# A change to a kernel

A Trainium2 kernel in Tile for eight cores. Each change is traced through the code before it is run; then its result is given, and at the end why.

## The inputs

From the reference program:

~~~python
kernel_name = 'mk_flamingo_gated_d1_seqx_r4_ca9f71'
~~~

The reference program's inputs, by name, type and shape, before any split over the cores:

~~~text
x: bfloat16 [4, 512, 256]
ctx_512: bfloat16 [4, 1601, 128]
g_xattn: bfloat16 [1]
g_ffn: bfloat16 [1]
L0_xattn_Wk: bfloat16 [256, 256]
L0_xattn_bk: bfloat16 [256]
L0_xattn_Wq: bfloat16 [256, 256]
L0_xattn_bq: bfloat16 [256]
L0_xattn_Wv: bfloat16 [256, 256]
L0_xattn_bv: bfloat16 [256]
L0_xattn_Wck: bfloat16 [128, 256]
L0_xattn_bck: bfloat16 [256]
L0_xattn_Wcq: bfloat16 [256, 256]
L0_xattn_bcq: bfloat16 [256]
L0_xattn_Wcv: bfloat16 [128, 256]
L0_xattn_bcv: bfloat16 [256]
L0_xattn_Wp: bfloat16 [256, 256]
L0_xattn_bp: bfloat16 [256]
L0_ffn_sg: bfloat16 [704, 256]
L0_ffn_su: bfloat16 [704, 256]
L0_ffn_sd: bfloat16 [256, 704]
L0_ffn_rg: bfloat16 [7, 704, 256]
L0_ffn_ru: bfloat16 [7, 704, 256]
L0_ffn_rd: bfloat16 [7, 256, 704]
L0_ffn_wr: bfloat16 [7, 256]
L0_ffn_rb: bfloat16 [7]
~~~

## The kernel

This version passes the check below.

~~~python
from concourse import mybir
import concourse.bass as bass
from concourse.masks import make_identity
from concourse.kernels.custom_comms.mesh import tile_mesh_allgather_device
BF = mybir.dt.bfloat16
F32 = mybir.dt.float32
F16 = mybir.dt.float16
U32 = mybir.dt.uint32
I32 = mybir.dt.int32
AF = mybir.ActivationFunctionType
OP = mybir.AluOpType
PSUM = bass.MemoryType.PSUM
T = 512
C = 256
CC = 128
S = 1601
NCH = 13
SP = NCH * 128
NEG = -1.0e30
S_LOW, S_HIGH = 1.0e-25, 1.0e30
I = 704
E = 7
EPS = 1e-5
WIDE = 272
MOFF = [0, 128, 256, 384, 512, 576]
def input_shard_spec():
    b = ("core_a", "core_b")
    return {"x": (b, None, None), "ctx_512": (b, None, None)}
def kernel(tc, ins, outs):
    nc = tc.nc
    v, sc, gp, te, sy = nc.vector, nc.scalar, nc.gpsimd, nc.tensor, nc.sync
    x = ins["x"][0]
    ctx = ins["ctx_512"][0]
    W = {k[9:]: a[:] for k, a in ins.items() if k.startswith("L0_xattn_")}
    Fw = {k[7:]: a[:] for k, a in ins.items() if k.startswith("L0_ffn_")}
    out = outs[0][:]
    par_v = nc.vector.partition_id() % 2
    import contextlib
    with contextlib.ExitStack() as st:
        def pool(name, bufs, space=None):
            kw = {"space": space} if space else {}
            return st.enter_context(tc.tile_pool(name=name, bufs=bufs, **kw))
        cp = pool("const", 1)
        wp = pool("work", 2)
        pp = pool("probs", 4)
        hp = pool("hid", 4)
        psS = pool("psS", 2, PSUM)
        psV = pool("psV", 1, PSUM)
        psG = pool("psG", 2, PSUM)
        psD = pool("psD", 1, PSUM)
        def ct(shape, dt, name):
            return cp.tile(shape, dt, name=name)
        flow = []
        def run(gen):
            for _ in gen:
                pass
        made = {}
        def once(shape, dt, name):
            if name not in made:
                made[name] = ct(shape, dt, name)
            return made[name]
        xp = ct([128, 2, 2, C], BF, "xp")
        sy.dma_start(out=xp[:], in_=x.rearrange("(a p two) c -> p a two c", two=2, p=128))
        ctxT = ct([128, 1, SP], BF, "ctxT")
        sy.dma_start(out=ctxT[:, :, 0:1600], in_=ctx[0:1600, :], transpose=True)
        v.memset(ctxT[:, :, 1600:SP], 0.0)
        sy.dma_start(out=ctxT[:, 0, 1600:1601], in_=ctx[1600:1601, :].rearrange("a c -> c a"))
        xa = ct([128, 4, C], BF, "xa")
        sy.dma_start(out=xa[:], in_=x.rearrange("(a p) c -> p a c", p=128))
        def load_w(eng, name, k):
            t = ct([128, k, C], BF, "w_" + name)
            eng.dma_start(out=t[:], in_=W[name].rearrange("(k p) o -> p k o", p=128))
            return t
        bcol = ct([128, 4, 2], BF, "bcol")
        def load_b(eng, i, n):
            eng.dma_start(out=bcol[:, i, :], in_=W[n].rearrange("(k p) -> p k", p=128))
        Wck = load_w(sc, "Wck", 1)
        Wcq = load_w(sc, "Wcq", 2)
        load_b(sc, 0, "bcq")
        Wcv = load_w(sc, "Wcv", 1)
        Wk = load_w(sy, "Wk", 2)
        Wv = load_w(sy, "Wv", 2)
        Wq = load_w(sy, "Wq", 2)
        Wp = load_w(sy, "Wp", 2)
        brow = ct([128, C], BF, "brow")
        gts = ct([128, 2], BF, "gts")
        rbb = ct([128, E], BF, "rbb")
        wr = ct([128, C], BF, "wr")
        identf = ct([128, 128], F32, "identf")
        ident = ct([128, 128], F16, "ident")
        half = ct([128, 4], F32, "halfc")
        hm = ct([128, 8, 1], F16, "hm")
        hmf = ct([128, 8], F32, "hmf")
        m2 = ct([128, 2, 64], BF, "m2")
        mask = ct([128, 1, 64], BF, "mask")
        Vc = ct([128, NCH, 16, 17], F16, "Vc")
        Vs = ct([128, 4, 16, 17], F16, "Vs")
        pz = ct([128, 8, 128], BF, "pz")
        bcolf = ct([128, 4, 2], F32, "bcolf")
        xo = ct([128, 2, C], BF, "xo")
        ho = ct([128, 2, C], F16, "ho")
        hoT = ct([128, 2, 256], F16, "hoT")
        KcT = ct([128, 2, SP], F16, "KcT")
        Qc = ct([128, 2, 2, 8, 128], F16, "Qc")
        Qs = ct([128, 2, 2, 8, 128], F16, "Qs")
        gT, uT, dT = [], [], []
        for e in range(E + 1):
            g_s = Fw["sg"] if e == 0 else Fw["rg"][e - 1]
            u_s = Fw["su"] if e == 0 else Fw["ru"][e - 1]
            d_s = Fw["sd"] if e == 0 else Fw["rd"][e - 1]
            g = ct([128, 2, I], BF, f"gT{e}")
            u = ct([128, 2, I], BF, f"uT{e}")
            d = ct([128, 5, C], BF, f"dT{e}")
            sy.dma_start(out=g[:], in_=g_s, transpose=True)
            sy.dma_start(out=u[:], in_=u_s, transpose=True)
            sy.dma_start(out=d[:, 0:5, :], in_=d_s[:, 0:640], transpose=True)
            if e == 0:
                dlast = ct([128, E + 1, C], BF, "dlast")
                sy.dma_start(out=dlast[:, 0:1, :], in_=d_s[:, 576:704], transpose=True)
            if e == 1:
                sy.dma_start(out=dlast[:, 1:E + 1, :].rearrange("p e c -> p (e c)").unsqueeze(1),
                             in_=Fw["rd"].rearrange("e c i -> (e c) i")[:, 576:704], transpose=True)
            gT.append(g)
            uT.append(u)
            dT.append(d)
        def rstd_of(var, n):
            r = wp.tile([128, n], F32, name="rstd")
            ve = wp.tile([128, n], F32, name="ve")
            v.tensor_scalar(ve[:], var, EPS, None, OP.add)
            gp.tensor_tensor(r[:], ve[:], half[:, 0:n], OP.pow)
            return r
        def stats(mv, i, src):
            bs = wp.tile([128, 6], F32, name="bs")
            v.bn_stats(bs[:], src)
            v.bn_aggr(mv[:, i, :], bs[:])
        def centre(dst, src, i, mv, r):
            v.tensor_scalar(dst[:, i, :], src[:, i, :], mv[:, i, 0:1], r[:, i:i + 1],
                            OP.subtract, OP.mult)
        def mask_heads(eng, Q, g, a, qb, h0, h1):
            n = h1 - h0
            return eng.tensor_tensor(Q[:, g, a, h0:h1], qb[:, a:a + 1, :].to_broadcast([128, n, 128]),
                              hm[:, h0:h1].to_broadcast([128, n, 128]), OP.mult)
        deferred = []
        def queries(Q, Wx, bi, g):
            ps = psG.tile([128, 512], F32, name="psq", tag="gu")
            for k in range(2):
                te.matmul(ps[:, 0:256], lhsT=Wx[:, k, 128 * g:128 * g + 128], rhs=hoT[:, k, :],
                          start=(k == 0), stop=(k == 1))
            qb = ct([128, 2, 128], F16, f"qb{bi}{g}")
            v.tensor_scalar(qb[:, 0], ps[:, 0:128], bcolf[:, bi, g:g + 1], None, OP.add)
            mask_heads(v, Q, g, 0, qb, 0, 4)
            if Q is Qc and g == 0:
                mask_heads(v, Q, g, 0, qb, 4, 6)
                for h in range(6, 8):
                    sc.activation(Q[:, g, 0, h, :], ps[:, 0:128], AF.Identity, scale=hmf[:, h:h + 1],
                                  bias=bhm[:, h:h + 1])
            else:
                mask_heads(gp, Q, g, 0, qb, 4, 8)
            v.tensor_scalar(qb[:, 1], ps[:, 128:256], bcolf[:, bi, g:g + 1], None, OP.add)
            deferred.append((Q, g, qb))
        def value_pair(j, eng):
            ps = psG.tile([128, 512], F32, name="psv", tag="gu")
            n = min(2, NCH - j)
            for i in range(n):
                te.matmul(ps[:, 256 * i:256 * i + 256], lhsT=ctxT[:, 0, 128 * (j + i):128 * (j + i) + 128],
                          rhs=Wcv[:, 0, :], start=True, stop=True)
            r = 65 if j == 12 else 128
            src = ps[0:r, 0:256 * n].rearrange("p (j h d) -> p (j h) d", j=n, h=16)
            dst = Vc[0:r, j:j + n, :, 0:16].rearrange("p j h d -> p (j h) d")
            if eng is sc:
                sc.copy(dst, src)
            else:
                eng.tensor_copy(dst, src)
        ET = mybir.EngineType
        by_hand = tc.manual_schedule(engines={ET.DVE, ET.PE, ET.Pool, ET.Activation})
        by_hand.__enter__()
        make_identity(nc, identf[:])
        gp.memset(hmf[:], 1.0)
        gp.affine_select(out=hmf[:], in_=hmf[:], compare_op=OP.is_ge, fill=0.0, base=0,
                         pattern=[[-16, 8]], channel_multiplier=1)
        gp.affine_select(out=hmf[:], in_=hmf[:], compare_op=OP.is_ge, fill=0.0, base=15,
                         pattern=[[16, 8]], channel_multiplier=-1)
        v.memset(half[:], -0.5)
        v.memset(m2[:], 1.0)
        gp.affine_select(out=m2[:], in_=m2[:], compare_op=OP.is_ge, fill=0.0, base=0,
                         pattern=[[1, 2], [2, 64]], channel_multiplier=-1)
        v.memset(Vc[:, 0:12, :, 16:17], 1.0)
        v.memset(Vc[:, 12, :, :], 0.0)
        v.memset(Vc[0:65, 12, :, 16:17], 1.0)
        v.memset(Vs[:, :, :, 16:17], 1.0)
        v.tensor_copy(ident[:], identf[:])
        v.tensor_copy(hm[:, :, 0], hmf[:])
        v.memset(pz[:], 0.0)
        gp.memset(wr[:], 0.0)
        for i, n in enumerate(("bq", "bv", "bcv")):
            load_b(gp, 1 + i, n)
        def cross_keys0(j):
            ps = psS.tile([128, 1024], F32, name="psk0", tag="s")
            n = min(1024, SP - j)
            for i in range(0, n, 512):
                w = min(512, n - i)
                te.matmul(ps[:, i:i + w], lhsT=Wck[:, 0, 0:128],
                          rhs=ctxT[:, 0, j + i:j + i + w], start=True, stop=True)
            sc.copy(KcT[:, 0, j:j + n], ps[:, 0:n])
        cross_keys0(0)
        cross_keys0(1024)
        mvo = ct([128, 2, 2], F32, "mvo")
        for i in range(2):
            stats(mvo, i, xp[:, i, bass.ds(par_v, 1), :].rearrange("p o c -> p (o c)"))
        ro = rstd_of(mvo[:, :, 1], 2)
        v.tensor_copy(xo[:].unsqueeze(2), xp[:, :, bass.ds(par_v, 1), :])
        v.tensor_copy(bcolf[:, 0:1], bcol[:, 0:1])
        bhm = ct([128, 8], F32, "bhm")
        v.tensor_scalar(bhm[:], hmf[:], bcolf[:, 0, 0:1], None, OP.mult)
        gp.dma_start(out=brow[:], in_=W["bp"].partition_broadcast(128))
        gp.dma_start(out=gts[:, 0:1], in_=ins["g_xattn"][:].partition_broadcast(128))
        gp.dma_start(out=gts[:, 1:2], in_=ins["g_ffn"][:].partition_broadcast(128))
        gp.dma_start(out=rbb[:], in_=Fw["rb"].partition_broadcast(128))
        gp.dma_start(out=wr[0:E, :], in_=Fw["wr"])
        for i in range(2):
            centre(ho, xo, i, mvo, ro)
        value_pair(0, sc)
        pts = [psD.tile([128, 1024], F16, name="pt0", tag="d"), psV.tile([128, 1024], F16, name="pt1", tag="pv")]
        for i in range(2):
            for k in range(2):
                te.transpose(pts[k][:, 128 * i:128 * i + 128], ho[:, i, 128 * k:128 * k + 128], ident[:])
        mva = ct([128, 4, 2], F32, "mva")
        for k in range(2):
            v.tensor_copy(hoT[:, k, :], pts[k][:, 0:256])
        queries(Qc, Wcq, 0, 0)
        value_pair(2, sc)
        for i in range(4):
            stats(mva, i, xa[:, i, :])
        ra = rstd_of(mva[:, :, 1], 4)
        v.tensor_copy(mask[:], m2[:, bass.ds(par_v, 1), :])
        mk = ct([128, 2, 128], BF, "mk")
        identb = ct([128, 128], BF, "identb")
        ones = ct([128, 128], BF, "ones")
        iota8 = ct([128, 8], F32, "iota8")
        KsT = ct([128, 2, 512], F16, "KsT")
        haT = ct([128, 2, 512], F16, "haT")
        tg = ct([128, 2], F32, "tg")
        tgq = ct([128, 1], F32, "tgq")
        tgh = ct([128, 1], F32, "tgh")
        xb = ct([128, 2, C], F32, "xb")
        wrT = ct([128, 2, 8], F32, "wrT")
        def self_keys(g):
            ps = psG.tile([128, 512], F32, name="psks", tag="gu")
            for k in range(2):
                te.matmul(ps[:], lhsT=Wk[:, k, 128 * g:128 * g + 128], rhs=haT[:, k, :],
                          start=(k == 0), stop=(k == 1))
            v.tensor_copy(KsT[:, g, :], ps[:])
        def keys1(j, eng):
            ps = psG.tile([128, 512], F32, name="psk1", tag="gu")
            w = min(512, SP - j)
            te.matmul(ps[:, 0:w], lhsT=Wck[:, 0, 128:256], rhs=ctxT[:, 0, j:j + w], start=True, stop=True)
            eng.tensor_copy(KcT[:, 1, j:j + w], ps[:, 0:w])
        def setup():
            ha = ct([128, 4, C], F16, "ha")
            value_pair(4, v)
            yield
            for i in range(4):
                centre(ha, xa, i, mva, ra)
            value_pair(6, v)
            yield
            v.tensor_copy(bcolf[:, 1:4], bcol[:, 1:4])
            value_pair(8, v)
            yield
            for k in range(2):
                pt = psG.tile([128, 1024], F16, name="pt", tag="gu")
                for i in range(4):
                    te.transpose(pt[:, 128 * i:128 * i + 128], ha[:, i, 128 * k:128 * k + 128], ident[:])
                v.tensor_copy(haT[:, k, :], pt[:, 0:512])
                yield
            queries(Qs, Wq, 1, 0)
            yield
            self_keys(0)
            yield
            value_pair(10, v)
            yield
            value_pair(12, v)
            yield
            for j in range(4):
                ps = psG.tile([128, 512], F32, name="psvs", tag="gu")
                for k in range(2):
                    te.matmul(ps[:, 0:256], lhsT=haT[:, k, 128 * j:128 * j + 128], rhs=Wv[:, k, :],
                              start=(k == 0), stop=(k == 1))
                v.tensor_copy(Vs[:, j, :, 0:16], ps[:, 0:256].rearrange("p (h d) -> p h d", h=16))
                if j % 2:
                    yield
            keys1(0, v)
            yield
            queries(Qc, Wcq, 0, 1)
            yield
            keys1(512, v)
            yield
            queries(Qs, Wq, 1, 1)
            yield
            keys1(1024, v)
            yield
            keys1(1536, v)
            self_keys(1)
            yield
            for Q, g, qb in deferred:
                mask_heads(gp, Q, g, 1, qb, 0, 8)
            v.memset(ones[:], 1.0)
            v.memset(mk[:, 0, 64:128], 0.0)
            v.memset(mk[:, 1, 0:64], NEG)
            v.tensor_scalar(mk[:, 0, 0:64], mask[:, 0, :], 1.0, -NEG, OP.subtract, OP.mult)
            v.tensor_copy(mk[:, 1, 64:128], mk[:, 0, 0:64])
            v.tensor_copy(identb[:], identf[:])
            gp.iota(iota8[:], pattern=[[1, 8]], base=0, channel_multiplier=0,
                    allow_small_or_imprecise_dtypes=True)
            sc.activation(tg[:], gts[:], AF.Tanh)
            v.tensor_scalar(tgq[:], tg[:, 1:2], 0.25, None, OP.mult)
            v.tensor_scalar(tgh[:], tg[:, 1:2], 0.5, None, OP.mult)
            bvs = ct([128, 2, 1], F16, "bvs")
            v.tensor_tensor(bvs[:], bcolf[:, 2, :].unsqueeze(2), bcolf[:, 3, :].unsqueeze(2), OP.add)
            bvr = ct([128, 2, 128], F16, "bvr")
            v.tensor_copy(bvr[:], bvs[:].to_broadcast([128, 2, 128]))
            wrf = ct([128, C], F32, "wrf")
            v.tensor_copy(wrf[:], wr[:])
            yield
            yield
            psb = psD.tile([128, 512], F32, name="psb", tag="d")
            for k in range(2):
                te.matmul(psb[:, 0:256], lhsT=bvr[:, k, :], rhs=Wp[:, k, :], start=(k == 0), stop=(k == 1))
            bpf = ct([128, C], F32, "bpf")
            v.tensor_tensor(bpf[:], psb[:, 0:256], brow[:], OP.add)
            for a in range(2):
                v.scalar_tensor_tensor(xb[:, a, :], bpf[:], tg[:, 0:1], xo[:, a, :], OP.mult, OP.add)
            v.memset(dlast[0:64], 0.0)
            yield
            pt = psD.tile([128, 512], F32, name="ptw", tag="d")
            for k in range(2):
                te.transpose(pt[:, 128 * k:128 * k + 128], wrf[:, 128 * k:128 * k + 128], identf[:])
            v.tensor_copy(wrT[:], pt[:, 0:256].rearrange("p (k t) -> p k t", k=2)[:, :, 0:8])
        def attention(between, finish):
            todo = []
            for a in range(2):
                for g in range(2):
                    blocks = [(0, j) for j in range(NCH)]
                    blocks[11:11] = [(1, j) for j in range(2 * a + 2)]
                    todo += [(a, g, s, j, i == 0, i == len(blocks) - 1) for i, (s, j) in enumerate(blocks)]
            fifo = []
            pvs = {}
            oks = {}
            yTs = {0: [], 1: []}
            for n in range(len(todo) + 2):
                if n < len(todo):
                    a, g, s, j, _, _ = todo[n]
                    K, Q = (KcT, Qc) if s == 0 else (KsT, Qs)
                    part = s == 1 and j == 2 * a + 1
                    diag = s == 1 and j >= 2 * a
                    ps = psS.tile([128, 1024], F32, name="pss", tag="s")
                    if part:
                        te.matmul(ps[:, 0:512], lhsT=K[:, g, 128 * j:128 * j + 128],
                                  rhs=Q[:, g, a, :, 64:128], start=True, stop=True)
                        P = pz
                        sc.activation(P[:, :, 64:128], ps[:, 0:512].rearrange("p (h q) -> p h q", h=8),
                                      AF.Exp, scale=0.25)
                        v.tensor_tensor(P[:, :, 64:128], P[:, :, 64:128], mask[:].to_broadcast([128, 8, 64]), OP.mult)
                    else:
                        for i in range(2):
                            te.matmul(ps[:, 512 * i:512 * i + 512], lhsT=K[:, g, 128 * j:128 * j + 128],
                                      rhs=Q[:, g, a, 4 * i:4 * i + 4, :], start=True, stop=True)
                        P = pp.tile([128, 8, 128], BF, name="P")
                        sc.activation(P[:], ps[:].rearrange("p (h q) -> p h q", h=8), AF.Exp, scale=0.25)
                        if diag:
                            v.tensor_tensor(P[:, :, 0:64], P[:, :, 0:64], mask[:].to_broadcast([128, 8, 64]), OP.mult)
                    fifo.append(P)
                if n >= 2:
                    a, g, s, j, first, last = todo[n - 2]
                    V = Vc if s == 0 else Vs
                    P = fifo.pop(0)
                    if first:
                        pvs[g] = psV.tile([128, 512], F32, name="pv", tag="pv")
                    pvv = pvs[g][:, 0:272].rearrange("p (s h d) -> p s h d", s=2, h=8)
                    for h in range(8):
                        te.matmul(pvv[:, s, h, :], lhsT=P[:, h, :], rhs=V[:, j, 8 * g + h, :],
                                  start=(first and h == 0), stop=(last and h == 7), skip_group_check=True)
                    if last:
                        rc = wp.tile([128, 2, 8, 1], F32, name="rc")
                        v.reciprocal(rc[:], pvv[:, :, :, 16:17])
                        end = a == 1 and g == 1
                        tr = normalise(a, g, pvv, rc, yTs[a], *((psV, "pv", sc) if end else ()))
                        next(tr)
                        sums = wp.tile([128, 2, 8, 1], F32, name="sums")
                        v.tensor_copy(sums[:], pvv[:, :, :, 16:17])
                        if g == 0:
                            oks[a] = wp.tile([128, 2], F32, name="ok")
                        sm = wp.tile([128, 2, 8, 1], F32, name="sm")
                        v.tensor_scalar(sm[:], sums[:], S_LOW, None, OP.is_gt)
                        v.scalar_tensor_tensor(sm[:], sums[:], S_HIGH, sm[:], OP.is_lt, OP.mult)
                        v.tensor_reduce(oks[a][:, g:g + 1], sm[:].rearrange("p s h o -> p (s h o)"),
                                        mybir.AxisListType.X, OP.min)
                        flow.append(tr)
                        if g == 1:
                            flow.append(finish(a, yTs[a], oks[a]))
                if n < len(todo) + 1:
                    between(n)
        def flag_of(a, ok):
            okb = wp.tile([128, 2], BF, name="okb")
            v.tensor_copy(okb[:], ok[:])
            ps = psG.tile([128, 512], F32, name="psok", tag="gu")
            te.matmul(ps[:, 0:2], lhsT=ones[:], rhs=okb[:], start=True, stop=True)
            bad = ct([128, 2], I32, f"bad{a}")
            v.tensor_scalar(bad[:], ps[:, 0:2], 127.5, None, OP.is_lt)
            v.tensor_tensor(bad[:, 0:1], bad[:, 0:1], bad[:, 1:2], OP.max)
            return bad
        def normalise(a, g, pvv, rc, yT, pool=psD, tag="d", eng=None):
                yt = wp.tile([128, 2, 8, 16], F32, name="yt")
                v.tensor_tensor(yt[:], pvv[:, :, :, 0:16], rc[:].to_broadcast([128, 2, 8, 16]), OP.mult)
                y = wp.tile([128, 8, 16], F16, name="y")
                v.tensor_tensor(y[:], yt[:, 0], yt[:, 1], OP.add)
                yield
                yield
                pt = pool.tile([128, 1024], F16, name="pty", tag=tag)
                te.transpose(pt[:, 0:128], y[:].rearrange("p h d -> p (h d)"), ident[:])
                if len(yT) == g:
                    yT.append(ct([128, 128], F16, f"yT{a}{g}"))
                if eng is sc:
                    sc.copy(yT[g][:], pt[:, 0:128])
                    yield
                else:
                    v.tensor_copy(yT[g][:], pt[:, 0:128])
        def safe_attention(a, yT):
            nself = 128 * (2 * a + 2)
            mb_ = wp.tile([128, 2, 512], F32, name="mb")
            gp.memset(mb_[:], 0.0)
            gp.affine_select(out=mb_[:], in_=mb_[:], compare_op=OP.is_ge, fill=NEG, base=256 * a,
                             pattern=[[1, 2], [-1, 512]], channel_multiplier=2)
            mq = wp.tile([128, 1, 512], F32, name="mq")
            v.tensor_copy(mq[:], mb_[:, bass.ds(par_v, 1), :])
            for g in range(2):
                mx = wp.tile([128, 2, 8, 4], F32, name="mx")
                v.memset(mx[:], 3.0 * NEG)
                for h in range(8):
                    for c, j in enumerate(range(0, 1600, 512)):
                        n = min(512, S - j)
                        ps = psG.tile([128, 512], F32, name="psm", tag="gu")
                        te.matmul(ps[:, 0:n], lhsT=Qc[:, g, a, h, :], rhs=KcT[:, g, j:j + n], start=True, stop=True)
                        v.tensor_reduce(mx[:, 0, h, c:c + 1], ps[:, 0:n], mybir.AxisListType.X, OP.max)
                    ps = psG.tile([128, 512], F32, name="psm", tag="gu")
                    te.matmul(ps[:, 0:nself], lhsT=Qs[:, g, a, h, :], rhs=KsT[:, g, 0:nself], start=True, stop=True)
                    ms = wp.tile([128, 512], F32, name="ms")
                    v.tensor_tensor(ms[:, 0:nself], ps[:, 0:nself], mq[:, 0, 0:nself], OP.add)
                    v.tensor_reduce(mx[:, 1, h, 0:1], ms[:, 0:nself], mybir.AxisListType.X, OP.max)
                m = wp.tile([128, 2, 8], F32, name="m")
                v.tensor_reduce(m[:], mx[:], mybir.AxisListType.X, OP.max)
                md = wp.tile([128, 2, 8, 128], BF, name="md")
                for s in range(2):
                    for h in range(8):
                        v.tensor_scalar(md[:, s, h, :], ident[:], m[:, s, h:h + 1], -1.0, OP.mult, OP.mult)
                pv = psD.tile([128, 512], F32, name="pvs", tag="d")
                pvv = pv[:, 0:272].rearrange("p (s h d) -> p s h d", s=2, h=8)
                blocks = [(0, j) for j in range(NCH)] + [(1, j) for j in range(2 * a + 2)]
                for bi, (s, j) in enumerate(blocks):
                    K, V, Q = (KcT, Vc, Qc) if s == 0 else (KsT, Vs, Qs)
                    diag = s == 1 and j >= 2 * a
                    ps = psS.tile([128, 1024], F32, name="pss", tag="s")
                    for i in range(2):
                        o = ps[:, 512 * i:512 * i + 512]
                        te.matmul(o, lhsT=K[:, g, 128 * j:128 * j + 128], rhs=Q[:, g, a, 4 * i:4 * i + 4, :],
                                  start=True, stop=False)
                        te.matmul(o, lhsT=ones[:], rhs=md[:, s, 4 * i:4 * i + 4, :], start=False, stop=not diag)
                        if diag:
                            d = j - 2 * a
                            te.matmul(o, lhsT=identb[:], rhs=mk[:, d:d + 1, :].to_broadcast([128, 4, 128]),
                                      start=False, stop=True)
                    P = pp.tile([128, 8, 128], BF, name="P")
                    sc.activation(P[:], ps[:].rearrange("p (h q) -> p h q", h=8), AF.Exp, scale=0.25)
                    for h in range(8):
                        te.matmul(pvv[:, s, h, :], lhsT=P[:, h, :], rhs=V[:, j, 8 * g + h, :],
                                  start=(bi == 0 and h == 0), stop=(bi == len(blocks) - 1 and h == 7),
                                  skip_group_check=True)
                rc = wp.tile([128, 2, 8, 1], F32, name="rc")
                v.reciprocal(rc[:], pvv[:, :, :, 16:17])
                run(normalise(a, g, pvv, rc, yT, psG, "gu"))
        res = [ct([128, WIDE], BF, "res0"), ct([128, C], BF, "res1")]
        def post(a, yT, st, pool=psD, tag="d"):
            ps = pool.tile([128, 512], F32, name="psp", tag=tag)
            for k in range(2):
                te.matmul(ps[:, 0:256], lhsT=yT[k][:], rhs=Wp[:, k, :], start=(k == 0), stop=(k == 1))
            acc = once([128, 1, C], F32, f"acc{a}")
            v.scalar_tensor_tensor(acc[:, 0, :], ps[:, 0:256], tg[:, 0:1], xb[:, a, :], OP.mult, OP.add)
            mv = wp.tile([128, 2], F32, name="mv")
            bs = wp.tile([128, 6], F32, name="bs")
            v.bn_stats(bs[:], acc[:, 0, :])
            v.bn_aggr(mv[:], bs[:])
            r = rstd_of(mv[:, 1:2], 1)
            h2 = wp.tile([128, C], F16, name="h2")
            v.tensor_scalar(h2[:], acc[:, 0, :], mv[:, 0:1], r[:], OP.subtract, OP.mult)
            yield
            yield
            yield
            if pool is psV:
                yield
            pt = pool.tile([128, 1024], F16, name="pth", tag=tag)
            for k in range(2):
                te.transpose(pt[:, 128 * k:128 * k + 128], h2[:, 128 * k:128 * k + 128], ident[:])
            h2T = once([128, 2, 128], F16, f"h2T{a}")
            src = pt[:, 0:256].rearrange("p (k t) -> p k t", k=2)
            if pool is psV:
                sc.copy(h2T[:], src)
            else:
                v.tensor_copy(h2T[:], src)
            st.update(acc=acc, h2T=h2T, mv=mv, r=r)
            yield
        def route(a, st, gate, pool=psD, tag="d"):
            acc, mv, r = st["acc"], st["mv"], st["r"]
            h2 = wp.tile([128, C], F32, name="h2f")
            v.tensor_scalar(h2[:], acc[:, 0, :], mv[:, 0:1], r[:], OP.subtract, OP.mult)
            yield
            pt = pool.tile([128, 512], F32, name="ptf", tag=tag)
            for k in range(2):
                te.transpose(pt[:, 128 * k:128 * k + 128], h2[:, 128 * k:128 * k + 128], identf[:])
            h2Tf = wp.tile([128, 2, 128], F32, name="h2Tf")
            v.tensor_copy(h2Tf[:], pt[:, 0:256].rearrange("p (k t) -> p k t", k=2))
            yield
            ps = pool.tile([128, 512], F32, name="psl", tag=tag)
            for k in range(2):
                te.matmul(ps[:, 0:8], lhsT=h2Tf[:, k, :], rhs=wrT[:, k, :], start=(k == 0), stop=(k == 1))
            lg = wp.tile([128, 8], F32, name="lg")
            v.memset(lg[:, 7:8], -3.0e38)
            v.tensor_tensor(lg[:, 0:E], ps[:, 0:E], rbb[:], OP.add)
            top = wp.tile([128, 8], F32, name="top")
            v.max(top[:], lg[:])
            ix = wp.tile([128, 8], U32, name="ix")
            v.max_index(ix[:], top[:], lg[:])
            ixf = wp.tile([128, 2], F32, name="ixf")
            v.tensor_copy(ixf[:], ix[:, 0:2])
            dl = wp.tile([128, 1], F32, name="dl")
            v.tensor_tensor(dl[:], top[:, 0:1], top[:, 1:2], OP.subtract)
            th = wp.tile([128, 1], F32, name="th")
            sc.activation(th[:], dl[:], AF.Tanh, scale=0.5)
            yield
            w2 = wp.tile([128, 2], F32, name="w2")
            v.tensor_scalar(w2[:, 0:1], th[:], 1.0, gate[:], OP.add, OP.mult)
            v.tensor_scalar(w2[:, 1:2], th[:], -1.0, gate[:], OP.mult, OP.mult)
            v.tensor_tensor(w2[:, 1:2], w2[:, 1:2], gate[:], OP.add)
            o1 = wp.tile([128, 8], F32, name="o1")
            v.tensor_scalar(o1[:], iota8[:], ixf[:, 0:1], w2[:, 0:1], OP.is_equal, OP.mult)
            o2 = wp.tile([128, 8], F32, name="o2")
            v.tensor_scalar(o2[:], iota8[:], ixf[:, 1:2], w2[:, 1:2], OP.is_equal, OP.mult)
            we = once([128, 8], F32, f"we{a}")
            st.update(we=we, routed=v.tensor_tensor(we[:], o1[:], o2[:], OP.add).ins)
            yield
        exps_left = [True]
        def ffn_early(a, acc, h2T, we, routed):
            def down(e, hb):
                dn = psD.tile([128, 512], F32, name="dn", tag="d")
                for m in range(6):
                    te.matmul(dn[:, 0:256], lhsT=hb[:, m, :], rhs=dT[e][:, m, :] if m < 5 else dlast[:, e, :],
                              start=(m == 0), stop=(m == 5))
                w = tgh[:] if e == 0 else we[:, e - 1:e]
                dst = res[a][:, 0:C] if e == E else acc[:, 0, :]
                v.scalar_tensor_tensor(dst, dn[:, 0:256], w, acc[:, 0, :], OP.mult, OP.add)
            prev = None
            for e in range(E + 1):
                hb = hp.tile([128, 6, 128], BF, name="hb")
                for m in range(0, 6, 2):
                    gu = psG.tile([128, 2, 2, 128], F32, name="gu", tag="gu")
                    for q, wt in enumerate((gT[e], uT[e])):
                        for r in range(2):
                            o = MOFF[m + r]
                            for k in range(2):
                                te.matmul(gu[:, q, r, :], lhsT=wt[:, k, o:o + 128], rhs=h2T[:, k, :],
                                          start=(k == 0), stop=(k == 1))
                    t = hp.tile([128, 2, 128], BF, name="t")
                    if exps_left[0]:
                        sc.activation(t[:], gu[:, 0], AF.Tanh, scale=0.5)
                        p = hp.tile([128, 2, 128], BF, name="p")
                        v.scalar_tensor_tensor(p[:], t[:], 1.0, gu[:, 0], OP.add, OP.mult)
                        v.tensor_tensor(hb[:, m:m + 2, :], p[:], gu[:, 1], OP.mult)
                    else:
                        sc.activation(t[:], gu[:, 0], AF.Silu)
                        v.scalar_tensor_tensor(hb[:, m:m + 2, :], t[:], 2.0, gu[:, 1], OP.mult, OP.mult)
                    yield
                    if m == 2 and prev:
                        down(*prev)
                        yield
                prev = (e, hb)
            down(*prev)
            yield
        def ffn_late(a, st):
            acc, h2T = st["acc"], st["h2T"]
            def down(e, hb):
                dn = psD.tile([128, 512], F32, name="dnb", tag="d")
                for m in range(6):
                    te.matmul(dn[:, 0:256], lhsT=hb[:, m, :], rhs=dT[e][:, m, :] if m < 5 else dlast[:, e, :],
                              start=(m == 0), stop=(m == 5))
                    if m == 2:
                        yield
                w = tg[:, 1:2] if e == 0 else st["we"][:, e - 1:e]
                dst = res[a][:, 0:C] if e == E else acc[:, 0, :]
                v.scalar_tensor_tensor(dst, dn[:, 0:256], w, acc[:, 0, :], OP.mult, OP.add)
                yield
            prev = iter(())
            for e in range(E + 1):
                hb = hp.tile([128, 6, 128], BF, name="hb")
                for m in range(0, 6, 3):
                    gu = psS.tile([128, 2, 4, 128], F32, name="gub", tag="s")
                    for q, wt in enumerate((gT[e], uT[e])):
                        for r in range(3):
                            o = MOFF[m + r]
                            for k in range(2):
                                te.matmul(gu[:, q, r, :], lhsT=wt[:, k, o:o + 128], rhs=h2T[:, k, :],
                                          start=(k == 0), stop=(k == 1))
                    t = hp.tile([128, 3, 128], BF, name="tb")
                    sc.activation(t[:], gu[:, 0, 0:3], AF.Silu)
                    v.tensor_tensor(hb[:, m:m + 3, :], t[:], gu[:, 1, 0:3], OP.mult)
                    next(prev, None)
                    yield
                prev = down(e, hb)
            for _ in prev:
                pass
        ov = out.rearrange("b (a p two) c -> a p b (two c)", two=2, p=128)
        def share(a, name):
            every = ct([128, 8, WIDE if a == 0 else C], BF, f"every{a}{name}")
            tile_mesh_allgather_device(tc, every[:], res[a][:], "R p f -> S p R f",
                                       replica_groups=[list(range(8))])
            if a == 0:
                o4 = out.rearrange("b (a p two) c -> a p b two c", two=2, p=128)[0]
                for b in range(4):
                    (sy if b % 2 else sc).dma_start(out=o4[:, b], in_=every[:, 2 * b:2 * b + 2, 0:C])
            else:
                ev = every[:].rearrange("p (b two) c -> p b (two c)", two=2)
                sy.dma_start(out=ov[a, :, 0:2], in_=ev[:, 0:2])
                sc.dma_start(out=ov[a, :, 2:4], in_=ev[:, 2:4])
            return every
        pieces = setup()
        state = {}
        def finish(a, yT, ok):
            st = state[a] = {"y": yT}
            where = (psV, "pv") if a else (psD, "d")
            if a == 0:
                run(pieces)
            yield from post(a, yT, st, *where)
            if a == 1:
                state["late"] = ffn_late(1, st)
            yield from route(a, st, tgh if a else tgq, *where)
            st["bad"] = flag_of(a, ok)
            if a == 0:
                v.tensor_copy(res[0][:, C:WIDE], st["bad"][:, 0:1].to_broadcast([128, WIDE - C]))
                state["early"] = ffn_early(0, st["acc"], st["h2T"], st["we"], st["routed"])
        def between(n):
            if flow:
                if next(flow[0], None) is None and not flow[0].gi_frame:
                    flow.pop(0)
            if 0 not in state:
                next(pieces, None)
            elif "early" in state and n % 8:
                next(state["early"], None)
        attention(between, finish)
        exps_left[0] = False
        early = state["early"]
        for gen in flow:
            for _ in gen:
                if next(early, 0) is not None and "late" in state:
                    next(state["late"], None)
        run(early)
        by_hand.__exit__(None, None, None)
        badA, yA = state[0]["bad"], state[0]["y"]
        badB, yB = state[1]["bad"], state[1]["y"]
        again = share(0, "first")
        with tc.manual_schedule(engines={ET.DVE, ET.PE, ET.Activation}):
            run(state["late"])
        bad = ct([128, 2], I32, "bad")
        v.tensor_tensor(bad[:, 0:1], badA[:, 0:1], badB[:, 0:1], OP.max)
        anyA = ct([128, 1], F32, "anyA")
        v.tensor_reduce(anyA[:], again[:, :, C:C + 1].rearrange("p r o -> p (r o)"), mybir.AxisListType.X, OP.max)
        v.tensor_copy(bad[:, 1:2], anyA[:])
        flags = [nc.values_load(bad[0:1, i:i + 1], min_val=0, max_val=1,
                                skip_runtime_bounds_check_because="a comparison's 0 or 1") for i in range(2)]
        with tc.If(flags[0] > 0):
            for a, y in ((0, yA), (1, yB)):
                safe_attention(a, y)
                st = {}
                run(post(a, y, st))
                run(route(a, st, tgh))
                run(ffn_late(a, st))
        with tc.If(flags[1] > 0):
            share(0, "again")
        share(1, "first")
~~~

## The check

Each version is built for the chip and then run in the instruction-level simulator with its race detector on. The run must end, and the outputs must be finite and agree with the reference within bounds. A version can fail by a data race, a semaphore race, a deadlock, NaN or inf, wrong values, a read of memory that it has not written, or a refusal by the build. The simulator fills memory that was never written with NaN and refuses most reads of bytes that still belong to an earlier tile. Tile gives a tile its slot at its first write; tiles of one tag take their slots in the order in which the code first writes them, while other ready work may be reordered; a deadlock over slots is found when the kernel is built.

## Change 1, to the kernel above

~~~diff
--- before.py
+++ after.py
@@ -257,49 +257,59 @@
             eng.tensor_copy(KcT[:, 1, j:j + w], ps[:, 0:w])
         def setup():
             ha = ct([128, 4, C], F16, "ha")
-            value_pair(4, v)
-            yield
-            for i in range(4):
-                centre(ha, xa, i, mva, ra)
-            value_pair(6, v)
-            yield
-            v.tensor_copy(bcolf[:, 1:4], bcol[:, 1:4])
-            value_pair(8, v)
-            yield
-            for k in range(2):
+            def self_values(j):
+                ps = psG.tile([128, 512], F32, name="psvs", tag="gu")
+                for i in range(2):
+                    for k in range(2):
+                        te.matmul(ps[:, 256 * i:256 * i + 256], lhsT=haT[:, k, 128 * (j + i):128 * (j + i) + 128],
+                                  rhs=Wv[:, k, :], start=(k == 0), stop=(k == 1))
+                v.tensor_copy(Vs[:, j:j + 2, :, 0:16].rearrange("p j h d -> p (j h) d"),
+                              ps[:].rearrange("p (j h d) -> p (j h) d", j=2, h=16))
+            def transposed(k):
                 pt = psG.tile([128, 1024], F16, name="pt", tag="gu")
                 for i in range(4):
                     te.transpose(pt[:, 128 * i:128 * i + 128], ha[:, i, 128 * k:128 * k + 128], ident[:])
                 v.tensor_copy(haT[:, k, :], pt[:, 0:512])
-                yield
+            yield
+            yield
+            value_pair(4, v)
+            yield
+            keys1(0, v)
+            yield
+            for i in range(4):
+                centre(ha, xa, i, mva, ra)
+            value_pair(6, v)
+            v.tensor_copy(bcolf[:, 1:4], bcol[:, 1:4])
+            yield
             queries(Qs, Wq, 1, 0)
             yield
+            transposed(0)
+            yield
+            value_pair(8, v)
+            yield
+            transposed(1)
+            yield
+            value_pair(10, v)
+            yield
             self_keys(0)
             yield
-            value_pair(10, v)
+            queries(Qc, Wcq, 0, 1)
             yield
             value_pair(12, v)
             yield
-            for j in range(4):
-                ps = psG.tile([128, 512], F32, name="psvs", tag="gu")
-                for k in range(2):
-                    te.matmul(ps[:, 0:256], lhsT=haT[:, k, 128 * j:128 * j + 128], rhs=Wv[:, k, :],
-                              start=(k == 0), stop=(k == 1))
-                v.tensor_copy(Vs[:, j, :, 0:16], ps[:, 0:256].rearrange("p (h d) -> p h d", h=16))
-                if j % 2:
-                    yield
-            keys1(0, v)
-            yield
-            queries(Qc, Wcq, 0, 1)
+            self_values(0)
+            yield
+            queries(Qs, Wq, 1, 1)
             yield
             keys1(512, v)
             yield
-            queries(Qs, Wq, 1, 1)
-            yield
             keys1(1024, v)
             yield
+            self_values(2)
+            yield
+            self_keys(1)
+            yield
             keys1(1536, v)
-            self_keys(1)
             yield
             for Q, g, qb in deferred:
                 mask_heads(gp, Q, g, 1, qb, 0, 8)
@@ -335,12 +345,22 @@
             for k in range(2):
                 te.transpose(pt[:, 128 * k:128 * k + 128], wrf[:, 128 * k:128 * k + 128], identf[:])
             v.tensor_copy(wrT[:], pt[:, 0:256].rearrange("p (k t) -> p k t", k=2)[:, :, 0:8])
+        pending = []
+        def settle(keep=0):
+            while len(pending) > keep:
+                pending.pop(0)()
+        def gap(n=1):
+            for _ in range(n):
+                if pending:
+                    pending.pop(0)()
+        last_check = []
         def attention(between, finish):
             todo = []
             for a in range(2):
                 for g in range(2):
                     blocks = [(0, j) for j in range(NCH)]
-                    blocks[11:11] = [(1, j) for j in range(2 * a + 2)]
+                    at = 11 if a or g else 13
+                    blocks[at:at] = [(1, j) for j in range(2 * a + 2)]
                     todo += [(a, g, s, j, i == 0, i == len(blocks) - 1) for i, (s, j) in enumerate(blocks)]
             fifo = []
             pvs = {}
@@ -369,6 +389,9 @@
                         if diag:
                             v.tensor_tensor(P[:, :, 0:64], P[:, :, 0:64], mask[:].to_broadcast([128, 8, 64]), OP.mult)
                     fifo.append(P)
+                if n == len(todo) + 1:
+                    between(n)
+                    settle()
                 if n >= 2:
                     a, g, s, j, first, last = todo[n - 2]
                     V = Vc if s == 0 else Vs
@@ -389,11 +412,16 @@
                         v.tensor_copy(sums[:], pvv[:, :, :, 16:17])
                         if g == 0:
                             oks[a] = wp.tile([128, 2], F32, name="ok")
-                        sm = wp.tile([128, 2, 8, 1], F32, name="sm")
-                        v.tensor_scalar(sm[:], sums[:], S_LOW, None, OP.is_gt)
-                        v.scalar_tensor_tensor(sm[:], sums[:], S_HIGH, sm[:], OP.is_lt, OP.mult)
-                        v.tensor_reduce(oks[a][:, g:g + 1], sm[:].rearrange("p s h o -> p (s h o)"),
-                                        mybir.AxisListType.X, OP.min)
+                        def check(a=a, g=g, sums=sums):
+                            sm = wp.tile([128, 2, 8, 1], F32, name="sm")
+                            v.tensor_scalar(sm[:], sums[:], S_LOW, None, OP.is_gt)
+                            v.scalar_tensor_tensor(sm[:], sums[:], S_HIGH, sm[:], OP.is_lt, OP.mult)
+                            v.tensor_reduce(oks[a][:, g:g + 1], sm[:].rearrange("p s h o -> p (s h o)"),
+                                            mybir.AxisListType.X, OP.min)
+                        if end:
+                            last_check.append(check)
+                        else:
+                            check()
                         flow.append(tr)
                         if g == 1:
                             flow.append(finish(a, yTs[a], oks[a]))
@@ -413,8 +441,8 @@
                 v.tensor_tensor(yt[:], pvv[:, :, :, 0:16], rc[:].to_broadcast([128, 2, 8, 16]), OP.mult)
                 y = wp.tile([128, 8, 16], F16, name="y")
                 v.tensor_tensor(y[:], yt[:, 0], yt[:, 1], OP.add)
-                yield
-                yield
+                for _ in range(2 if eng is sc else 5 if g == 0 else 3):
+                    yield
                 pt = pool.tile([128, 1024], F16, name="pty", tag=tag)
                 te.transpose(pt[:, 0:128], y[:].rearrange("p h d -> p (h d)"), ident[:])
                 if len(yT) == g:
@@ -484,17 +512,22 @@
                 te.matmul(ps[:, 0:256], lhsT=yT[k][:], rhs=Wp[:, k, :], start=(k == 0), stop=(k == 1))
             acc = once([128, 1, C], F32, f"acc{a}")
             v.scalar_tensor_tensor(acc[:, 0, :], ps[:, 0:256], tg[:, 0:1], xb[:, a, :], OP.mult, OP.add)
+            gap()
             mv = wp.tile([128, 2], F32, name="mv")
             bs = wp.tile([128, 6], F32, name="bs")
             v.bn_stats(bs[:], acc[:, 0, :])
+            yield
             v.bn_aggr(mv[:], bs[:])
             r = rstd_of(mv[:, 1:2], 1)
+            gap()
+            yield
+            gap()
             h2 = wp.tile([128, C], F16, name="h2")
             v.tensor_scalar(h2[:], acc[:, 0, :], mv[:, 0:1], r[:], OP.subtract, OP.mult)
             yield
-            yield
-            yield
             if pool is psV:
+                gap()
+                yield
                 yield
             pt = pool.tile([128, 1024], F16, name="pth", tag=tag)
             for k in range(2):
@@ -511,29 +544,33 @@
             acc, mv, r = st["acc"], st["mv"], st["r"]
             h2 = wp.tile([128, C], F32, name="h2f")
             v.tensor_scalar(h2[:], acc[:, 0, :], mv[:, 0:1], r[:], OP.subtract, OP.mult)
+            gap()
             yield
             pt = pool.tile([128, 512], F32, name="ptf", tag=tag)
             for k in range(2):
                 te.transpose(pt[:, 128 * k:128 * k + 128], h2[:, 128 * k:128 * k + 128], identf[:])
             h2Tf = wp.tile([128, 2, 128], F32, name="h2Tf")
             v.tensor_copy(h2Tf[:], pt[:, 0:256].rearrange("p (k t) -> p k t", k=2))
+            gap()
             yield
             ps = pool.tile([128, 512], F32, name="psl", tag=tag)
             for k in range(2):
                 te.matmul(ps[:, 0:8], lhsT=h2Tf[:, k, :], rhs=wrT[:, k, :], start=(k == 0), stop=(k == 1))
             lg = wp.tile([128, 8], F32, name="lg")
             v.memset(lg[:, 7:8], -3.0e38)
+            gap()
             v.tensor_tensor(lg[:, 0:E], ps[:, 0:E], rbb[:], OP.add)
             top = wp.tile([128, 8], F32, name="top")
             v.max(top[:], lg[:])
             ix = wp.tile([128, 8], U32, name="ix")
             v.max_index(ix[:], top[:], lg[:])
-            ixf = wp.tile([128, 2], F32, name="ixf")
-            v.tensor_copy(ixf[:], ix[:, 0:2])
             dl = wp.tile([128, 1], F32, name="dl")
             v.tensor_tensor(dl[:], top[:, 0:1], top[:, 1:2], OP.subtract)
             th = wp.tile([128, 1], F32, name="th")
             sc.activation(th[:], dl[:], AF.Tanh, scale=0.5)
+            ixf = wp.tile([128, 2], F32, name="ixf")
+            v.tensor_copy(ixf[:], ix[:, 0:2])
+            gap()
             yield
             w2 = wp.tile([128, 2], F32, name="w2")
             v.tensor_scalar(w2[:, 0:1], th[:], 1.0, gate[:], OP.add, OP.mult)
@@ -555,12 +592,22 @@
                               start=(m == 0), stop=(m == 5))
                 w = tgh[:] if e == 0 else we[:, e - 1:e]
                 dst = res[a][:, 0:C] if e == E else acc[:, 0, :]
-                v.scalar_tensor_tensor(dst, dn[:, 0:256], w, acc[:, 0, :], OP.mult, OP.add)
+                def add():
+                    v.scalar_tensor_tensor(dst, dn[:, 0:256], w, acc[:, 0, :], OP.mult, OP.add)
+                if exps_left[0]:
+                    add()
+                else:
+                    pending.append(add)
             prev = None
             for e in range(E + 1):
                 hb = hp.tile([128, 6, 128], BF, name="hb")
                 for m in range(0, 6, 2):
-                    gu = psG.tile([128, 2, 2, 128], F32, name="gu", tag="gu")
+                    settle(2)
+                    if exps_left[0] or m != 2:
+                        gu = psG.tile([128, 512], F32, name="gu", tag="gu")
+                    else:
+                        gu = psS.tile([128, 1024], F32, name="gus", tag="s")
+                    gu = gu[:, 0:512].rearrange("p (q r t) -> p q r t", q=2, r=2)
                     for q, wt in enumerate((gT[e], uT[e])):
                         for r in range(2):
                             o = MOFF[m + r]
@@ -575,31 +622,39 @@
                         v.tensor_tensor(hb[:, m:m + 2, :], p[:], gu[:, 1], OP.mult)
                     else:
                         sc.activation(t[:], gu[:, 0], AF.Silu)
-                        v.scalar_tensor_tensor(hb[:, m:m + 2, :], t[:], 2.0, gu[:, 1], OP.mult, OP.mult)
+                        def up(hb=hb, m=m, t=t, gu=gu):
+                            v.scalar_tensor_tensor(hb[:, m:m + 2, :], t[:], 2.0, gu[:, 1], OP.mult, OP.mult)
+                        pending.append(up)
                     yield
                     if m == 2 and prev:
+                        settle(2)
                         down(*prev)
                         yield
                 prev = (e, hb)
+            settle()
             down(*prev)
             yield
         def ffn_late(a, st):
             acc, h2T = st["acc"], st["h2T"]
             def down(e, hb):
+                settle(1)
                 dn = psD.tile([128, 512], F32, name="dnb", tag="d")
                 for m in range(6):
                     te.matmul(dn[:, 0:256], lhsT=hb[:, m, :], rhs=dT[e][:, m, :] if m < 5 else dlast[:, e, :],
                               start=(m == 0), stop=(m == 5))
                     if m == 2:
                         yield
-                w = tg[:, 1:2] if e == 0 else st["we"][:, e - 1:e]
-                dst = res[a][:, 0:C] if e == E else acc[:, 0, :]
-                v.scalar_tensor_tensor(dst, dn[:, 0:256], w, acc[:, 0, :], OP.mult, OP.add)
+                def add():
+                    w = tg[:, 1:2] if e == 0 else st["we"][:, e - 1:e]
+                    dst = res[a][:, 0:C] if e == E else acc[:, 0, :]
+                    v.scalar_tensor_tensor(dst, dn[:, 0:256], w, acc[:, 0, :], OP.mult, OP.add)
+                pending.append(add)
                 yield
             prev = iter(())
             for e in range(E + 1):
                 hb = hp.tile([128, 6, 128], BF, name="hb")
                 for m in range(0, 6, 3):
+                    settle(1)
                     gu = psS.tile([128, 2, 4, 128], F32, name="gub", tag="s")
                     for q, wt in enumerate((gT[e], uT[e])):
                         for r in range(3):
@@ -609,12 +664,16 @@
                                           start=(k == 0), stop=(k == 1))
                     t = hp.tile([128, 3, 128], BF, name="tb")
                     sc.activation(t[:], gu[:, 0, 0:3], AF.Silu)
-                    v.tensor_tensor(hb[:, m:m + 3, :], t[:], gu[:, 1, 0:3], OP.mult)
+                    def up(hb=hb, m=m, t=t, gu=gu):
+                        v.tensor_tensor(hb[:, m:m + 3, :], t[:], gu[:, 1, 0:3], OP.mult)
+                    pending.append(up)
                     next(prev, None)
                     yield
                 prev = down(e, hb)
+            settle()
             for _ in prev:
                 pass
+            settle()
         ov = out.rearrange("b (a p two) c -> a p b (two c)", two=2, p=128)
         def share(a, name):
             every = ct([128, 8, WIDE if a == 0 else C], BF, f"every{a}{name}")
@@ -640,6 +699,8 @@
             if a == 1:
                 state["late"] = ffn_late(1, st)
             yield from route(a, st, tgh if a else tgq, *where)
+            for check in last_check:
+                check()
             st["bad"] = flag_of(a, ok)
             if a == 0:
                 v.tensor_copy(res[0][:, C:WIDE], st["bad"][:, 0:1].to_broadcast([128, WIDE - C]))
@@ -660,6 +721,7 @@
                 if next(early, 0) is not None and "late" in state:
                     next(state["late"], None)
         run(early)
+        settle()
         by_hand.__exit__(None, None, None)
         badA, yA = state[0]["bad"], state[0]["y"]
         badB, yB = state[1]["bad"], state[1]["y"]
~~~

### Trace

1. The diff, hunk by hunk.
 - `setup()` is reordered. `self_values(j)` packs two Vs blocks into one "gu" tile. `transposed(k)` becomes a function. Two empty yields come first.
 - `pending`, `settle`, `gap` and `last_check` are added.
 - `attention`: self blocks of (a=0, g=0) move to position 13. On the last trip `between(n)` and `settle()` run before the PV matmuls. The final ok check is postponed.
 - `normalise`: 2, 5 or 3 yields. `post` and `route`: yields moved, `gap()` added, `ixf` moved.
 - `ffn_early` and `ffn_late`: `up` and `add` are queued, and one "gu" tile in three comes from psS tag "s".
 - `finish` calls `last_check`; `settle()` is added after `run(early)`.

2. Setup against attention: is each value written before the code reads it? `between(n)` does one `next(pieces)` per trip until state holds 0, except on trips when flow is non-empty, where it still runs because 0 is not in state. Segments by trip:
 - n=0 and n=1 empty; n=2 value_pair(4); n=3 keys1(0); n=4 centre and value_pair(6); n=5 queries(Qs,0); n=6 transposed(0); n=7 value_pair(8); n=8 transposed(1); n=9 value_pair(10); n=10 self_keys(0); n=11 queries(Qc,g1); n=12 value_pair(12); n=13 self_values(0); n=14 queries(Qs,g1); n=15 keys1(512); n=16 keys1(1024); n=17 self_values(2); n=18 self_keys(1); n=19 keys1(1536); n=20 masks and the rest.

3. `queries(Qs, Wq, 1, 0)` at n=5 comes before `transposed`. It uses `rhs=hoT[:, k, :]`, not haT, and hoT is filled before setup. It also reads `bcolf[:, 1, 0:1]`, written in n=4 by `v.tensor_copy(bcolf[:, 1:4], bcol[:, 1:4])`. This closes.

4. V reads for a=0, g=0: the PV at trip n uses block n-2, before `between(n)`. Vc block 4 is read at trip 6, written at n=2. Block 6 is read at trip 8, written n=4. Block 8 is read at trip 10, written n=7. Block 10 is read at 12, written n=9. Block 12 is read at trip 14, written n=12. Blocks 0 to 3 precede attention. All are in order.

5. Self blocks of (0,0) are todo indices 13 and 14. Scores at trip 13 read KsT[:,0], written n=10, and Qs[:,0,0], written n=5. Their PV is at trips 15 and 16, reading Vs 0 and 1, written n=13 by `self_values(0)`. In order.

6. (0,1) begins at index 15: scores read KcT[:,1,0:128] (n=3) and Qc[:,1,0] (n=11). Block 4 is index 19, needing columns 512 to 639, written n=15. Block 8 is index 23, written n=16. Block 12 needs columns 1536 and on: (0,1) has `at`=11, so block 12 is index 15+14=29, written n=19. Self blocks are index 26 and 27, needing KsT[:,1] (n=18) and Qs[:,1,0] (n=14). In order.

7. Index 30 starts a=1, reading Qc[:,0,1]. `mask_heads(gp, Q, g, 1, qb, 0, 8)` runs at n=20, with `deferred` holding all four entries because the queries calls at n=5, 11 and 14 are past. Its hm and qb exist. Vs blocks 2 and 3, written n=17, are read after trip 40. In order.

8. Does the tail of setup finish before its readers? n=20 masks; n=21 the bare yield segment; n=22 psb with xb; n=23 ptw and end. psb uses psD tag "d", one slot, also used by `normalise` `pty`. The first `last` is index 14, at trip 16; flow gets tr after `next(tr)`. With g == 0 there are five yields: the first `next` stops at yield 1, `between(16)` to yield 2, and so on through yield 5 at 19, with pty written at trip 20. All pty accesses sit in that step, then psb follows. No psD tile stays open across it. tg, written n=20, precedes xb at n=22.

9. `normalise` ending: the generator returns None from `next(flow[0], None)` both at a yield and at the end, so `gi_frame` decides. It pops when finished. For `end`, pool psV and an extra yield after the copy: two initial yields as before.

10. Could yT be missing when `finish` runs? flow order is FIFO, so post(a) follows normalise g=0 and g=1. `if len(yT) == g` holds in that order.

11. wp has two buffers per tag. `sums` is kept in the postponed `check`: allocated at the last PV, tag "sums". Only one allocation follows none, so its slot stays. `oks` tag "ok" is two tiles, a=0 and a=1; both fit. `sm` is tile per check. `ok` columns: oks[1][:,1:2] is written by the last check before `flag_of(a, ok)`. But `finish(0)` also loops `for check in last_check`: it runs around trips 30 to 45, while last_check is filled only at trip len(todo)+1. Can finish(0) still be pending? len(todo)=15+15+17+17=64. (0,1) ends at index 29, trip 31; finish(0) needs about three trips for normalise and eight for post and route. It ends near trip 43. Empty list then, so the check is called once.

12. mv and r in `post`/`route`: the tags mv, bs, rstd and ve have two buffers. Yields now sit between bn_stats and bn_aggr; other users of "bs" in that window? finish(0) and finish(1) are strictly serial in flow, and `safe_attention` is later. `stats` was used before attention. No crossing.

13. `gap()` in post and route pops pending items. During finish(0) pending is empty: early starts only after it, and while `exps_left[0]` is true `ffn_early` adds at once. But does `between(n)` or `settle()` at the last trip matter? pending is empty, so `settle()` is a no-op. At n=65, `between(65)` was formerly excluded; 65 % 8 is 1, so early advances once. Flow at that trip: the (1,0) normalise was pushed at trip 48 and is long done; empty. `fifo` and scores are unaffected.

14. After attention, `exps_left[0] = False`. Late binding in `down`'s `add`: it closes over local dn, w and dst of that call, so fresh each time. `up` binds by defaults. In `ffn_late` `add` closes over the generator's dn and e, per generator. `acc` is the same.

15. The crux: is each `up` issued before the down matmuls that read hb? In early, expert e-1's ups are m=0,2,4. After m=4's up is pending, e's m=0 and m=2 ups are appended, then `settle(2)` leaves at most the last two, which are e's own m=0 and m=2 if nothing else was appended after. Late's items and adds share the list, in FIFO order, so e-1's ups are older than e's two; the last two are never e-1's. Closed. For the final expert `settle()` empties it. `down` itself then appends add; `yield`; `settle()` after `run(early)`.

16. Late: `prev = down(e, hb)` is first advanced at e+1, m=0, after that trip's up is appended; `settle(1)` leaves at most that one, so expert e's two ups are out. At e=7, `settle()` precedes the drain. The second half of `down` runs at m=3: reads the same hb. Interleaving keeps this.

17. Slot order: psD "d" has one slot. Early's dn has pending add; the next dn's first matmul needs the release, so the safe order has add before it in code. A next early dn: `settle(2)` is before, with at least two later ups. Add(e-1) is followed by m=4, m=0 and m=2 ups, so it is out. But late's dnb takes the same slot: after early's dn add is pending, late's `down` does `settle(1)` and its last item is late's own up, appended just before `next(prev)`; early's add is therefore out. Reverse: late allocates dnb, issues m 0..2 and yields; its add comes one late step later, yet early may allocate dn between. The loop advances early once or more per late step. Is that new? The old code had the same half-open dnb, with early's dn between. Does the loop allow it? state["late"] appears once post(1) has run; late then steps alongside early through the few route yields: about four or five `next` calls plus the end. Late's first `down` starts at late step 3 (e=1, m=0), finishes at step 4. Early does `down` once per four yields.

18. How many steps occur then? Flow holds normalise(end) and finish(1). Post's last yield comes before late is created, so late exists from the following resume. That resume creates late and runs route to its first yield: late step 1. Then yields 2, 3, 4: steps 2, 3, 4; then flag_of, with no body. Late step 3 opens dnb, step 4 closes. Early's `next` between them must not be a down. The early step number now depends on yields: normalise(end): two initial plus one yields; the first was consumed. At trip 65 that tr was pushed after between(65), so the drain's body runs at yield 2 and yield 3: 2 steps. Finish(1): post yields: after stats, after aggr, after h2, two psV yields, final: 6; formerly 3+1+1=5. Route: 4. Early steps in the drain: 2+6+4=12; the risky one is step 12, between late step 3 (11th body) and late step 4 (12th).

19. Early's step total before the drain: "early" is set at the end of finish(0). Pushed at trip 31: tr for g=1 has 3 yields; `next(tr)` used 1; between(31), (32) at yields 2, 3; (33) ends and pops. (The g=0 tr, 16 to 20, is gone.) finish(0) starts trip 34: `run(pieces)`, post yields 4 (stats, aggr, h2, end): trips 34-37; route yields 38-41; trip 42 finishes and sets early, and `between(42)` then advances it, 42%8=2. Steps for n=42..65 excluding multiples of 8 (48, 56, 64): 24-3=21. Early yields: e=0 has 3; e≥1 has 4 (m0, m2, down, m4). Yield 21: 3+18, e=5 second. Step 12 of the drain is yield 33 = 3+30: 30 mod 4 = 2, an m=2 yield; downs are at 3 mod 4. Step 11 is 29 mod 4 = 1, m=0. So no down falls between; down comes at yield 34, in `run(early)`, after late step 4.

20. But late step 4's add was appended to pending and should precede the dn at yield 34: before `down`, `settle(2)` runs with pending tail. Order: step 12 early appends e's m=2 up (yield 33), then late step 4 appends up(m=3) before `next(prev)`, then add. Pending now may be [.., up early m=2, up late, add late]. Resuming early: `settle(2)` keeps [up late, add late]. Then early `dn` is written to psD while dnb's reader `add` has not been issued. The slot "d" of one buffer still belongs to dnb, whose last reader comes later in code. 

21. Does something flush first? finish(1)'s final resume after late step 4 runs `last_check` and `flag_of`; no gap there. `run(early)` begins straight away: resume after yield 33 at `if m == 2 and prev: settle(2); down(*prev)`. No other pop. prev's own ups are out, but add late remains. PE's dn matmul waits for dnb's release, which needs DVE's add; with PE hand-scheduled, does add depend on anything behind dn on PE? Add waits only for dnb's matmuls, issued earlier, so PE-side order is not cyclic; DVE add precedes the dn add in pending. The stall is in slot allocation: dn's first write precedes in code a read of dnb, and engines in manual order. Release of dnb depends on all accessors, and add is queued on DVE ahead of dn's add. That resolves: up late, add late, both without waiting on dn.

22. psG and psS likewise: early's `gus` uses psS tag "s" with late's `gub`, two slots, each with pending ups; `settle(2)` keeps two. At early m=2, kept items could be up(gub) and another, reading earlier tiles of "s"; a third tile waits for an older up, which sits earlier on DVE and needs only earlier PE work. Acyclic in the same way. hb slots: hp has four per tag, early and late each use two at a time; `t` and `tb` have four.

23. Accumulation order: late's add for e=0 uses tg and acc before e=1 through FIFO. `we` is used in add for e=1, which is after route. Step 4's add is e=0: uses tg. In `ffn_late` the later e reads `st["we"]` at call time. Early res[0] final add is settled before share. res[1] is written after `settle()`.

24. Zero regions: `self_values` packs two groups in one bank sequentially, group one finished before the second's start, which clears bits, not data, as the Trainium skill's PSUM page states. Fine.

25. Forecast: data order holds everywhere. The riskiest place is step 20's dn written while dnb's add is queued; the add waits on nothing behind dn, so it should resolve, unless slots are granted strictly in code order, which makes D the leading failure.

Verdict before the run: it passes the check (chance of passing: 66 in 100).

### Result

The version passed the check.

## Why change 1 passed

A near version read memory that it had not written, or went out of bounds:

~~~text
concourse.bass_interp.WorkerFailure: Worker process crashed during simulation: 8 (exit code 1)
Worker 8 raised RuntimeError: Attempt to read data for sbuf tensor res0_324 (id: 88) accessed memory that's partially uninitialized
~~~

From that version to this one:

~~~diff
--- before.py
+++ after.py
@@ -722,4 +722,5 @@
                     next(state["late"], None)
         run(early)
+        settle()
         by_hand.__exit__(None, None, None)
         badA, yA = state[0]["bad"], state[0]["y"]
~~~

It holds because every queued vector instruction is issued before its result is read, and the easiest place to lose one is the end of `ffn_early`. With `exps_left[0]` false, the last `down(*prev)` issues its matmuls and then only does `pending.append(add)`, and that `add` is the only writer of `res[0][:, 0:C]` ahead of `share(0, "first")`. No flush follows inside the generator.

By count, `early` yields 32 times. 21 are used up to trip 65 and the drain supplies 11 more, so the last `add` is queued at the drain's eleventh body. On the twelfth body `ffn_late` takes its first step. Its `settle(1)` keeps that `add`, and one `up` is queued behind it. `run(early)` finds nothing left, so only the new `settle()` issues the `add` before `share(0, "first")` reads `res[0][:]`.

The near version lacks exactly that line. There the `add` would come out at the next `settle(1)` in `run(state["late"])`, after `share`. Columns `C:WIDE` had already been written from `st["bad"]`, which fits "partially uninitialized" for `res0_324`. The rule comes from the code, that a queued closure is no instruction until popped, and from the message, that the unwritten bytes of `res0` may not be read here.

On a chip. No chip run of this version is shown, and a pass in the simulator leaves that open.

The trace in hindsight. The forecast was right. Steps 15 and 23 decided it ("Early res[0] final add is settled before share"), but the risk ranked first does not exist.

Step 17, "advances early once or more per late step", is false: `next(early, 0)` gives None at each yield, so `late` steps only once `early` is exhausted. That loop is unchanged, so step 17's "with early's dn between" is false of the old code too. Step 18's "late step 1" at the first route yield and its "steps 2, 3, 4" are false: the drain gives `late` one step, at the twelfth body. Step 19's "yield 33 = 3+30", an m=2 yield, is false: `early` has 3+28+1=32 yields. Its "Step 11 is 29 mod 4 = 1, m=0" is false as well, since that step is yield 32, after the last `down`, and its "yield 34" does not exist. Steps 20 and 21 inherit this: no `dnb` is open, and pending holds early's last `add` and late's first `up`. Step 22's mixing of `gus` with `gub` falls too; step 23's "Step 4's add" is indeed e=0, but it is queued in `run(state["late"])`, not in the drain. Step 25's slot doubt has no occasion.

To carry over. When a change queues instructions as closures, list for each generator what is still queued at its last yield, and find the flush that issues it before the next reader outside that generator. In a loop driven by `next(gen, default)`, work out what a plain yield returns before counting interleavings.
